# A change to a kernel

A Trainium2 kernel in Tile. Each change is traced through the code before it is run; then its result is given, and at the end why.

## The inputs

From the reference program:

~~~python
kernel_name = 'mk_prb_d1_jaxref_r4_a31bfd'
_drawn_inputs = setup_inputs
def setup_inputs(seed: int=0):
    np.random.seed(seed)
    _w = jnp.asarray
    def _L0_attn_setup():
        import jax, jax.numpy as jnp
        import numpy as np
        import math
        B, L, D_MODEL = (2, 512, 256)
        NUM_HEADS = 16
        FEATURE_DIM = 16
        HEAD_DIM = D_MODEL // NUM_HEADS
        EPS = 1e-12
        def taylor_exp(x):
            d = x.shape[-1]
            r2 = math.sqrt(2.0)
            rd = math.sqrt(d)
            rrd = math.sqrt(rd)
            x2 = (x[..., :, None] * x[..., None, :]).reshape(*x.shape[:-1], d * d) / r2
            ones = jnp.ones_like(x[..., :1])
            return jnp.concatenate([ones, x / rrd, x2 / rd], axis=-1)
        key = jax.random.key(seed)
        k0, k1, k2, k3, k4 = jax.random.split(key, 5)
        hidden_states = jax.random.normal(k0, (B, L, D_MODEL), dtype=jnp.float32)
        s = 1.0 / math.sqrt(D_MODEL)
        Wq = jax.random.normal(k1, (FEATURE_DIM * NUM_HEADS, D_MODEL), dtype=jnp.float32) * s
        Wk = jax.random.normal(k2, (FEATURE_DIM * NUM_HEADS, D_MODEL), dtype=jnp.float32) * s
        Wv = jax.random.normal(k3, (NUM_HEADS * HEAD_DIM, D_MODEL), dtype=jnp.float32) * s
        Wo = jax.random.normal(k4, (D_MODEL, NUM_HEADS * HEAD_DIM), dtype=jnp.float32) * s
        return {'hidden_states': hidden_states, 'Wq': Wq, 'Wk': Wk, 'Wv': Wv, 'Wo': Wo}
    _L0_attn_in = _L0_attn_setup()
    def _L0_ffn_setup():
        import jax, jax.numpy as jnp
        import numpy as np
        E = 8
        TOP_K = 2
        DIM = 256
        HID = 512
        key = jax.random.key(seed)
        k1, k2, k3, k4, k5 = jax.random.split(key, 5)
        s = 0.02
        x = jax.random.normal(k1, (2, 512, DIM), dtype=jnp.float32)
        Wg = jax.random.normal(k2, (DIM, E), dtype=jnp.float32) * s
        W1 = jax.random.normal(k3, (E, DIM, HID), dtype=jnp.float32) * s
        W2 = jax.random.normal(k4, (E, DIM, HID), dtype=jnp.float32) * s
        W3 = jax.random.normal(k5, (E, HID, DIM), dtype=jnp.float32) * s
        return {'x': x, 'Wg': Wg, 'W1': W1, 'W2': W2, 'W3': W3}
    _L0_ffn_in = _L0_ffn_setup()
    _d = {'L0_attn_hidden_states': _L0_attn_in['hidden_states'], 'L0_attn_Wq': _L0_attn_in['Wq'], 'L0_attn_Wk': _L0_attn_in['Wk'], 'L0_attn_Wv': _L0_attn_in['Wv'], 'L0_attn_Wo': _L0_attn_in['Wo'], 'L0_ffn_Wg': _L0_ffn_in['Wg'], 'L0_ffn_W1': _L0_ffn_in['W1'], 'L0_ffn_W2': _L0_ffn_in['W2'], 'L0_ffn_W3': _L0_ffn_in['W3']}
    _x0 = _d['L0_attn_hidden_states']
    _d['L0_attn_hidden_states'] = jax.random.normal(jax.random.fold_in(jax.random.key(seed), 1), (8, 512, 256), dtype=_x0.dtype)
    del _x0
    return _d
def setup_inputs(seed=0):
    import zlib
    import numpy as np
    out = dict(_drawn_inputs(seed))
    spreads = {}
    factors = {'L0_ffn_Wg': 3.884, 'L0_ffn_W1': 3.387, 'L0_ffn_W2': 3.356, 'L0_ffn_W3': 3.354}
    for name, (base, spread) in spreads.items():
        noise = np.random.default_rng([zlib.crc32(name.encode()), seed]).standard_normal(out[name].shape)
        drawn = base * np.exp(spread * noise) if base else spread * noise
        out[name] = jnp.asarray(drawn.astype(out[name].dtype))
    for name, factor in factors.items():
        out[name] = (out[name] * factor).astype(out[name].dtype)
    return out
~~~

## The kernel

This version passes the check below.

~~~python
from contextlib import ExitStack
import concourse.bass as bass
import concourse.tile as tile
from concourse import mybir
from concourse.masks import make_identity
from concourse._compat import with_exitstack
F32 = mybir.dt.float32
FR = mybir.dt.float32r
BF = mybir.dt.bfloat16
I32 = mybir.dt.int32
AF = mybir.ActivationFunctionType
ALU = mybir.AluOpType
AX = mybir.AxisListType
PSUM = bass.MemoryType.PSUM
B, L, D = 8, 512, 256
NH, HD = 16, 16
NT = B * L
NTILE = NT // 128
E, HID = 8, 512
GRP = 384
CAP = 3 * GRP
VW = NH * (HD + 1) + 16
EPS_LN = 1e-5
EPS_DEN = 1e-12
@with_exitstack
def kernel_body(
    ctx: ExitStack,
    tc: tile.TileContext,
    x: bass.AP,
    wqT: bass.AP,
    wkT: bass.AP,
    wvT: bass.AP,
    woT: bass.AP,
    wg: bass.AP,
    w1: bass.AP,
    w2: bass.AP,
    w3: bass.AP,
    out: bass.AP,
    cap: int = CAP,
):
    nc = tc.nc
    ngrp = cap // GRP
    nslot = E * cap
    nrows = nslot + 128
    xf = x.rearrange("b l c -> (b l) c")
    of = out.rearrange("b l c -> (b l) c")
    qd = tc.dram_tile([B, 2, 2, HD, 8, L], F32, name="qd")
    kd = tc.dram_tile([B, 2, HD, 2, 8, L], F32, name="kd")
    vd = tc.dram_tile([B, 128, 4, VW], F32, name="vd")
    yd = tc.dram_tile([B, 4, 128, L], F32, name="yd")
    zd = tc.dram_tile([B, NH, L], F32, name="zd")
    xa = tc.dram_tile([NT, D], F32, name="xa")
    xs = tc.dram_tile([nrows, D], F32, name="xs")
    ys = tc.dram_tile([nrows, D], F32, name="ys")
    wvd = tc.dram_tile([NT, E], F32, name="wvd")
    const = ctx.enter_context(tc.tile_pool(name="const", bufs=1))
    work = ctx.enter_context(ExitStack())
    att = work.enter_context(tc.tile_pool(name="att", bufs=2))
    ps = work.enter_context(tc.tile_pool(name="ps", bufs=2, space=PSUM))
    def ps_sc():
        return ps.tile([128, 512], F32, tag="sc", name="sc", bufs=4)
    def ps_av():
        return ps.tile([128, 512], F32, tag="av", name="av", bufs=2)
    def ps_ms():
        return ps.tile([128, 512], F32, tag="ms", name="ms", bufs=2)
    ident = const.tile([128, 128], F32, name="ident")
    make_identity(nc, ident)
    mask = const.tile([128, 128], F32, name="mask")
    nc.gpsimd.memset(mask, 1.0)
    nc.gpsimd.affine_select(
        mask, mask, pattern=[[1, 128]], compare_op=ALU.is_ge, fill=0.0, base=0, channel_multiplier=-1
    )
    trif = const.tile([128, 128], F32, name="trif")
    nc.vector.tensor_tensor(trif, mask, ident, ALU.subtract)
    tri = const.tile([128, 128], BF, name="tri")
    nc.vector.tensor_copy(tri, trif)
    ones = const.tile([128, 128], BF, name="ones")
    nc.gpsimd.memset(ones, 1.0)
    rowm = const.tile([128, 1], F32, name="rowm")
    nc.vector.tensor_reduce(rowm, ident[:, 16:128:32], AX.X, ALU.add)
    dcon = const.tile([128, B, 4], F32, name="dcon")
    for i in range(4):
        nc.gpsimd.memset(dcon[:, :, i : i + 1], 128.0 * i + 2.0 * EPS_DEN)
    nc.vector.tensor_scalar(dcon, dcon, rowm, None, ALU.mult)
    trash_i = const.tile([128, 1], I32, name="trash_i")
    nc.gpsimd.iota(trash_i, pattern=[[0, 1]], base=nslot, channel_multiplier=1)
    trash = const.tile([128, 1], F32, name="trash")
    nc.vector.tensor_copy(trash, trash_i)
    ew = const.tile([128, E], F32, name="ew")
    eoff = const.tile([128, E], F32, name="eoff")
    for e in range(E):
        nc.gpsimd.memset(ew[:, e : e + 1], float(E - e))
        nc.gpsimd.memset(eoff[:, e : e + 1], float(e * cap))
    zero = const.tile([128, 1024], F32, name="zero")
    nc.gpsimd.memset(zero, 0.0)
    z0 = 0
    while z0 < nrows:
        n = min(512, nrows - z0)
        nc.sync.dma_start(
            xs[z0 : z0 + n].rearrange("(p r) c -> p (r c)", p=128), zero[:, : n * 2]
        )
        z0 += n
    nc.sync.dma_start(ys[nslot:nrows], zero[:, :D])
    woh = const.tile([128, 2, D], FR, name="woh")
    wol = const.tile([128, 2, D], FR, name="wol")
    carry = const.tile([128, 4, B, 4], F32, name="carry")
    wsel = const.tile([128, NTILE, 2], F32, name="wsel")
    loc = const.tile([128, NTILE, 2], I32, name="loc")
    flag = const.tile([128, 1], I32, name="flag")
    def layernorm(pool, xt, xn, n):
        st = pool.tile([128, n, 6], F32, tag="st", name="st")
        mv = pool.tile([128, n, 2], F32, tag="mv", name="mv")
        for t in range(n):
            nc.vector.bn_stats(st[:, t, :], xt[:, t, :])
        for t in range(n):
            nc.vector.bn_aggr(mv[:, t, :], st[:, t, :])
        ve = pool.tile([128, n], F32, tag="ve", name="ve")
        nc.vector.tensor_scalar(ve, mv[:, :, 1], EPS_LN, None, ALU.add)
        sd = pool.tile([128, n], F32, tag="sd", name="sd")
        nc.scalar.activation(sd, ve, AF.Sqrt)
        r0 = pool.tile([128, n], F32, tag="r0", name="r0")
        nc.vector.reciprocal(r0, sd)
        t0 = pool.tile([128, n], F32, tag="t0", name="t0")
        nc.vector.tensor_tensor(t0, r0, r0, ALU.mult)
        nc.vector.tensor_tensor(t0, t0, ve, ALU.mult)
        nc.vector.tensor_scalar(t0, t0, -0.5, 1.5, ALU.mult, ALU.add)
        nc.vector.tensor_tensor(r0, r0, t0, ALU.mult)
        for t in range(n):
            nc.vector.tensor_scalar(
                xn[:, t, :], xt[:, t, :], mv[:, t, 0:1], r0[:, t : t + 1], ALU.subtract, ALU.mult
            )
    def split(hi, lo, src):
        nc.scalar.copy(hi, src)
        nc.vector.tensor_tensor(lo, src, hi.bitcast(F32), ALU.subtract)
    def mm3(acc, pairs):
        n = len(pairs)
        for i, (l, r) in enumerate(pairs):
            nc.tensor.matmul(acc, lhsT=l, rhs=r, start=i == 0, stop=i == n - 1)
    p0 = tc.tile_pool(name="p0", bufs=2)
    p0p = p0.__enter__()
    def load_split(src, rows, cols, hi, lo, name):
        raw = p0p.tile([128, rows, cols], F32, tag="wraw", name=name, bufs=2)
        nc.sync.dma_start(raw, src.rearrange("(k p) o -> p k o", p=128))
        nc.scalar.copy(hi, raw)
        nc.vector.tensor_tensor(lo, raw, hi.bitcast(F32), ALU.subtract)
        return raw
    wvg_h = p0p.tile([128, 2, D + E], FR, name="wvg_h", bufs=1)
    wvg_l = p0p.tile([128, 2, D + E], FR, name="wvg_l", bufs=1)
    wv_raw = load_split(wvT, 2, D, wvg_h[:, :, :D], wvg_l[:, :, :D], "wv_raw")
    wvp = p0p.tile([128, 2, 4, 128], F32, name="wvp", bufs=1)
    nc.gpsimd.memset(wvp, 0.0)
    for k in range(2):
        nc.gpsimd.tensor_copy(
            wvp[:, k].rearrange("p g (r s) -> p (g r) s", s=32)[:, :, :HD],
            wv_raw[:, k].rearrange("p (h d) -> p h d", d=HD),
        )
    load_split(wg, 2, E, wvg_h[:, :, D:], wvg_l[:, :, D:], "wg_raw")
    wqh = p0p.tile([128, 2, D], FR, name="wqh", bufs=1)
    wql = p0p.tile([128, 2, D], FR, name="wql", bufs=1)
    load_split(wqT, 2, D, wqh, wql, "wq_raw")
    wkh = p0p.tile([128, 2, D], FR, name="wkh", bufs=1)
    wkl = p0p.tile([128, 2, D], FR, name="wkl", bufs=1)
    load_split(wkT, 2, D, wkh, wkl, "wk_raw")
    load_split(woT, 2, D, woh, wol, "wo_raw")
    xn = p0p.tile([128, NTILE, D], F32, name="xn", bufs=1)
    lg = p0p.tile([128, NTILE, E], F32, name="lg", bufs=1)
    xsum = p0p.tile([128, 2, B, 4], F32, name="xsum", bufs=1)
    nc.gpsimd.memset(xsum, 0.0)
    for b in range(B):
        xt = p0p.tile([128, 4, D], F32, tag="xt", name="xt")
        nc.sync.dma_start(xt, x[b].rearrange("(t p) c -> p t c", p=128))
        layernorm(p0p, xt, xn[:, 4 * b : 4 * b + 4, :], 4)
        xh = p0p.tile([128, 2, L], FR, tag="xh", name="xh")
        xl = p0p.tile([128, 2, L], FR, tag="xl", name="xl")
        for k in range(2):
            pt = ps_sc()
            for t in range(4):
                nc.tensor.transpose(
                    pt[:, 128 * t : 128 * t + 128], xn[:, 4 * b + t, 128 * k : 128 * k + 128], ident
                )
            split(xh[:, k, :], xl[:, k, :], pt)
            nc.vector.tensor_reduce(
                xsum[:, k, b, 1:4], pt[:, : 3 * 128].rearrange("p (i n) -> p i n", n=128), AX.X, ALU.add
            )
        vst = p0p.tile([128, 4, VW], F32, tag="vst", name="vst")
        nc.gpsimd.memset(vst, 1.0)
        for t in range(4):
            pv = ps_ms()[:, : D + E]
            tk = slice(128 * t, 128 * t + 128)
            mm3(
                pv,
                [
                    (a[:, k, tk], w[:, k, :])
                    for k in range(2)
                    for a, w in ((xh, wvg_h), (xh, wvg_l), (xl, wvg_h))
                ],
            )
            nc.scalar.copy(
                vst[:, t, : NH * (HD + 1)].rearrange("p (h s) -> p h s", s=HD + 1)[:, :, :HD],
                pv[:, :D].rearrange("p (h d) -> p h d", d=HD),
            )
            nc.vector.tensor_copy(lg[:, 4 * b + t, :], pv[:, D:])
        nc.sync.dma_start(vd[b], vst)
        for wh, wl, dst, isq in ((wqh, wql, qd, True), (wkh, wkl, kd, False)):
            for j in range(2):
                pq = ps_sc()
                cs = slice(128 * j, 128 * j + 128)
                mm3(
                    pq,
                    [
                        (w[:, k, cs], a[:, k, :])
                        for k in range(2)
                        for w, a in ((wh, xh), (wh, xl), (wl, xh))
                    ],
                )
                qs = p0p.tile([128, 2, L], FR, tag="qs", name="qs", bufs=3)
                split(qs[:, 0, :], qs[:, 1, :], pq)
                if isq:
                    nc.sync.dma_start(dst[b, j].rearrange("a d p n -> (d p) a n"), qs.bitcast(F32))
                else:
                    for a in range(2):
                        nc.sync.dma_start(dst[b, j, :, a], qs[:, a, :].bitcast(F32))
    for i in range(2):
        nc.vector.tensor_tensor(
            xsum[:, :, :, i + 2], xsum[:, :, :, i + 2], xsum[:, :, :, i + 1], ALU.add
        )
    pc = ps_ms()
    for g in range(4):
        for k in range(2):
            nc.tensor.matmul(
                pc[:, 32 * g : 32 * g + 32],
                lhsT=wvp[:, k, g, :],
                rhs=xsum[:, k].rearrange("p b i -> p (b i)"),
                start=k == 0,
                stop=k == 1,
            )
    nc.vector.tensor_tensor(
        carry.rearrange("p g b i -> p g (b i)"),
        pc[:, :128].rearrange("p (g s) -> p g s", g=4),
        dcon.rearrange("p b i -> p (b i)").unsqueeze(1).to_broadcast([128, 4, 32]),
        ALU.add,
    )
    S3 = [128, NTILE, E]
    def rt(name, shape=S3, dt=F32):
        return p0p.tile(shape, dt, name=name, tag=name, bufs=1)
    def bc_e(t):
        return t.unsqueeze(2).to_broadcast(S3)
    def bc_t(t):
        return t.unsqueeze(1).to_broadcast(S3)
    tmp = rt("tmp")
    tmx = rt("tmx", [128, NTILE])
    v = [rt("v1", [128, NTILE]), rt("v2", [128, NTILE])]
    M = [rt("M1"), rt("M2")]
    lg2 = rt("lg2")
    for s in range(2):
        cur = lg if s == 0 else lg2
        nc.vector.tensor_reduce(v[s], cur, AX.X, ALU.max)
        nc.vector.tensor_tensor(tmp, cur, bc_e(v[s]), ALU.is_equal)
        nc.vector.tensor_tensor(tmp, tmp, bc_t(ew), ALU.mult)
        nc.vector.tensor_reduce(tmx, tmp, AX.X, ALU.max)
        nc.vector.tensor_tensor(M[s], tmp, bc_e(tmx), ALU.is_equal)
        if s == 0:
            nc.vector.scalar_tensor_tensor(lg2, M[0], -3.0e38, lg, ALU.mult, ALU.add)
    sel = rt("sel", S3, BF)
    nc.vector.tensor_tensor(sel, M[0], M[1], ALU.add)
    selr = sel.rearrange("p t e -> p (t e)")
    pr = ps_ms()
    nc.tensor.matmul(pr[:, : NTILE * E], lhsT=tri, rhs=selr, start=True, stop=True)
    pt_ = ps_ms()
    nc.tensor.matmul(pt_[:, : NTILE * E], lhsT=ones, rhs=selr, start=True, stop=True)
    sa = rt("sa")
    sb = rt("sb")
    nc.vector.memset(sa[:, 0:1, :], 0.0)
    nc.vector.tensor_copy(
        sa[:, 1:, :], pt_[:, : (NTILE - 1) * E].rearrange("p (t e) -> p t e", e=E)
    )
    tot = rt("tot", [128, E])
    cur, nxt = sa, sb
    d = 1
    while d < NTILE:
        nc.vector.tensor_copy(nxt[:, :d, :], cur[:, :d, :])
        nc.vector.tensor_tensor(nxt[:, d:, :], cur[:, d:, :], cur[:, : NTILE - d, :], ALU.add)
        cur, nxt = nxt, cur
        d *= 2
    nc.vector.tensor_tensor(
        tot, cur[:, NTILE - 1, :], pt_[:, (NTILE - 1) * E : NTILE * E], ALU.add
    )
    rank = rt("rank")
    nc.vector.tensor_tensor(
        rank, pr[:, : NTILE * E].rearrange("p (t e) -> p t e", e=E), cur, ALU.add
    )
    ovf = rt("ovf")
    nc.vector.tensor_scalar(ovf, rank, float(cap), None, ALU.is_ge)
    slot = rt("slot")
    nc.vector.tensor_tensor(slot, rank, bc_t(eoff), ALU.add)
    nc.vector.tensor_scalar(slot, slot, trash, None, ALU.subtract)
    novf = rt("novf")
    nc.vector.tensor_scalar(novf, ovf, -1.0, 1.0, ALU.mult, ALU.add)
    nc.vector.tensor_tensor(slot, slot, novf, ALU.mult)
    nc.vector.tensor_scalar(slot, slot, trash, None, ALU.add)
    locf = rt("locf", [128, NTILE, 2])
    for s in range(2):
        nc.vector.tensor_tensor(tmp, slot, M[s], ALU.mult)
        nc.vector.tensor_reduce(locf[:, :, s], tmp, AX.X, ALU.add)
    nc.vector.tensor_copy(loc, locf)
    ex = rt("ex", [128, NTILE])
    nc.vector.tensor_tensor(ex, v[1], v[0], ALU.subtract)
    nc.scalar.activation(ex, ex, AF.Exp)
    rd = rt("rd", [128, NTILE])
    nc.vector.tensor_scalar(rd, ex, 1.0, None, ALU.add)
    nc.vector.reciprocal(rd, rd)
    nc.vector.tensor_tensor(ex, ex, rd, ALU.mult)
    wk_ = [rd, ex]
    wov = rt("wov")
    for s in range(2):
        nc.vector.tensor_tensor(tmp, M[s], novf, ALU.mult)
        nc.vector.tensor_reduce(tmx, tmp, AX.X, ALU.add)
        nc.vector.tensor_tensor(wsel[:, :, s], tmx, wk_[s], ALU.mult)
    nc.vector.tensor_tensor(tmp, M[0], bc_e(wk_[0]), ALU.mult)
    nc.vector.tensor_tensor(wov, M[1], bc_e(wk_[1]), ALU.mult)
    nc.vector.tensor_tensor(wov, wov, tmp, ALU.add)
    nc.vector.tensor_tensor(wov, wov, ovf, ALU.mult)
    nc.sync.dma_start(wvd.rearrange("(t p) e -> p t e", p=128), wov)
    nc.vector.tensor_reduce(tmx[:, 0:1], tot, AX.X, ALU.max)
    nc.vector.tensor_scalar(tmx[:, 0:1], tmx[:, 0:1], float(cap), float(NTILE), ALU.is_gt, ALU.mult)
    nc.vector.tensor_copy(flag, tmx[:, 0:1])
    for t in range(NTILE):
        for s in range(2):
            ins = nc.gpsimd.indirect_dma_start(
                out=xs,
                out_offset=bass.IndirectOffsetOnAxis(ap=loc[:, t, s : s + 1], axis=0),
                in_=xn[:, t, :],
                in_offset=None,
            ).ins
            if t or s:
                tc.declare_no_dep(ins, group="dispatch", reason="slots are distinct")
            tc.add_to_no_dep_group("dispatch", ins)
    p0.__exit__(None, None, None)
    def attention(b):
        vt = att.tile([128, 4, VW], F32, tag="vt", name="vt")
        nc.sync.dma_start(vt, vd[b])
        for g in range(4):
            qt = att.tile([128, 2 * L], FR, tag="qt", name="qt", bufs=2)
            kt = att.tile([128, 2 * L], FR, tag="kt", name="kt", bufs=2)
            nc.sync.dma_start(
                qt.bitcast(F32),
                qd[b, :, :, :, 2 * g : 2 * g + 2, :]
                .rearrange("j a d p n -> (j a d) (p n)")
                .unsqueeze(1)
                .to_broadcast([64, 2, 2 * L]),
            )
            for j in range(2):
                for a in range(2):
                    o = 64 * j + 32 * a
                    nc.sync.dma_start(
                        kt[o : o + 32].bitcast(F32),
                        kd[b, j, :, :, 2 * g : 2 * g + 2, :].rearrange("d a p n -> (d a) (p n)"),
                    )
            pav = ps_av()
            for i in range(4):
                w = L - 128 * i
                n0 = min(128 * i, L - 256)
                A = att.tile([128, 4, w], F32, tag="A", name="A", bufs=4)
                for r in range(4):
                    p, j = r // 2, r % 2
                    o = 64 * j
                    psc = ps_sc()
                    nc.tensor.matmul(
                        psc[:, : L - n0],
                        lhsT=kt[o : o + 64, p * L + 128 * i : p * L + 128 * i + 128],
                        rhs=qt[o : o + 64, p * L + n0 : p * L + L],
                        start=True,
                        stop=True,
                    )
                    nc.scalar.activation(
                        A[:, r, :], psc[:, 128 * i - n0 : L - n0], AF.Square, bias=1.0, scale=0.25
                    )
                nc.vector.scalar_tensor_tensor(
                    A[:, :, :128],
                    A[:, :, :128],
                    1.0,
                    mask.unsqueeze(1).to_broadcast([128, 4, 128]),
                    ALU.add,
                    ALU.mult,
                )
                for r in range(4):
                    h = 4 * g + r
                    nc.tensor.matmul(
                        pav[32 * r : 32 * r + 32, 128 * i : L],
                        lhsT=vt[:, i, (HD + 1) * h : (HD + 1) * h + 32],
                        rhs=A[:, r, :],
                        start=i == 0,
                        stop=i == 3,
                    )
            av = att.tile([128, 4, 128], F32, tag="avs", name="avs")
            nc.vector.tensor_tensor(
                av,
                pav.rearrange("p (i n) -> p i n", n=128),
                carry[:, g, b, :].unsqueeze(2).to_broadcast([128, 4, 128]),
                ALU.add,
            )
            nc.sync.dma_start(yd[b, g], av.rearrange("p i n -> p (i n)"))
        den = att.tile([128, 64], F32, tag="den", name="den")
        yh4 = yd[b].rearrange("g (r s) n -> (g r) s n", s=32)
        nc.sync.dma_start(den, yh4[:, HD, :].rearrange("h (q n) -> h q n", n=64))
        nc.vector.reciprocal(den, den)
        nc.sync.dma_start(zd[b].rearrange("h (q n) -> (h q) n", n=64), den)
        yh = att.tile([128, 2, L], FR, tag="yh", name="yh", bufs=1)
        yl = att.tile([128, 2, L], FR, tag="yl", name="yl", bufs=1)
        for f in range(2):
            yn = att.tile([128, L], F32, tag="yn", name="yn")
            nc.sync.dma_start(yn, yh4[8 * f : 8 * f + 8, :HD, :])
            zn = att.tile([128, L], F32, tag="zn", name="zn")
            nc.sync.dma_start(
                zn, zd[b, 8 * f : 8 * f + 8, :].unsqueeze(1).to_broadcast([8, HD, L])
            )
            nc.gpsimd.tensor_tensor(yn, yn, zn, ALU.mult)
            split(yh[:, f, :], yl[:, f, :], yn)
        xr = att.tile([128, 4, D], F32, tag="xr", name="xr", bufs=1)
        nc.sync.dma_start(xr, x[b].rearrange("(t p) c -> p t c", p=128))
        for t in range(4):
            tk = slice(128 * t, 128 * t + 128)
            po = ps_ms()[:, :D]
            mm3(
                po,
                [
                    (a[:, f, tk], w[:, f, :])
                    for f in range(2)
                    for a, w in ((yh, woh), (yh, wol), (yl, woh))
                ],
            )
            nc.vector.tensor_tensor(xr[:, t, :], po, xr[:, t, :], ALU.add)
        nc.sync.dma_start(
            xa[L * b : L * b + L].rearrange("(t p) c -> p t c", p=128), xr
        )
    moe = work.enter_context(tc.tile_pool(name="moe", bufs=2))
    def weights(e):
        res = []
        for src, k, cols in ((w1[e], 2, HID), (w2[e], 2, HID), (w3[e], 4, D)):
            raw = moe.tile([128, 1024], F32, tag="raw", name="raw", bufs=2)
            nc.sync.dma_start(
                raw.rearrange("p (k o) -> p k o", k=k), src.rearrange("(k p) o -> p k o", p=128)
            )
            hi = moe.tile([128, 1024], FR, tag="whi", name="whi", bufs=5)
            lo = moe.tile([128, 1024], FR, tag="wlo", name="wlo", bufs=5)
            nc.vector.tensor_copy(hi, raw)
            nc.gpsimd.tensor_tensor(lo, raw, hi.bitcast(F32), ALU.subtract)
            res.append(
                (hi.rearrange("p (k o) -> p k o", k=k), lo.rearrange("p (k o) -> p k o", k=k))
            )
        return res
    def expert_group(e, gi, ws):
        (w1h, w1l), (w2h, w2l), (w3h, w3l) = ws
        base = e * cap + gi * GRP
        xr = moe.tile([128, 3, D], F32, tag="xsr", name="xsr")
        nc.sync.dma_start(xr, xs[base : base + GRP].rearrange("(t p) c -> p t c", p=128))
        xh = moe.tile([128, 2, GRP], FR, tag="xsh", name="xsh")
        xl = moe.tile([128, 2, GRP], FR, tag="xsl", name="xsl")
        for k in range(2):
            pt = ps_ms()
            for t in range(3):
                nc.tensor.transpose(
                    pt[:, 128 * t : 128 * t + 128], xr[:, t, 128 * k : 128 * k + 128], ident
                )
            split(xh[:, k, :], xl[:, k, :], pt[:, :GRP])
        ph = moe.tile([128, 4, GRP], FR, tag="ph", name="ph")
        pl = moe.tile([128, 4, GRP], FR, tag="pl", name="pl")
        for m in range(4):
            cs = slice(128 * m, 128 * m + 128)
            acc = []
            for wh, wl in ((w1h, w1l), (w2h, w2l)):
                pp = ps_sc()[:, :GRP]
                mm3(
                    pp,
                    [
                        (w[:, k, cs], a[:, k, :])
                        for k in range(2)
                        for w, a in ((wh, xh), (wh, xl), (wl, xh))
                    ],
                )
                acc.append(pp)
            sh = moe.tile([128, GRP], F32, tag="sh", name="sh")
            nc.scalar.activation(sh, acc[0], AF.Silu)
            nc.vector.tensor_tensor(sh, acc[1], sh, ALU.mult)
            nc.scalar.copy(ph[:, m, :], sh)
            nc.gpsimd.tensor_tensor(pl[:, m, :], sh, ph[:, m, :].bitcast(F32), ALU.subtract)
        yo = moe.tile([128, 3, D], F32, tag="yo", name="yo")
        for t in range(3):
            tk = slice(128 * t, 128 * t + 128)
            py = ps_ms()[:, :D]
            mm3(
                py,
                [
                    (a[:, m, tk], w[:, m, :])
                    for m in range(4)
                    for a, w in ((ph, w3h), (ph, w3l), (pl, w3h))
                ],
            )
            nc.scalar.copy(yo[:, t, :], py)
        nc.sync.dma_start(ys[base : base + GRP].rearrange("(t p) c -> p t c", p=128), yo)
    def combine(b):
        xr = moe.tile([128, 4, D], F32, tag="cx", name="cx")
        nc.sync.dma_start(xr, xa[L * b : L * b + L].rearrange("(t p) c -> p t c", p=128))
        for t in range(4):
            for s in range(2):
                yg = moe.tile([128, D], F32, tag="yg", name="yg", bufs=4)
                nc.gpsimd.indirect_dma_start(
                    out=yg,
                    out_offset=None,
                    in_=ys,
                    in_offset=bass.IndirectOffsetOnAxis(ap=loc[:, 4 * b + t, s : s + 1], axis=0),
                )
                nc.vector.scalar_tensor_tensor(
                    xr[:, t, :], yg, wsel[:, 4 * b + t, s : s + 1], xr[:, t, :], ALU.mult, ALU.add
                )
        nc.sync.dma_start(of[L * b : L * b + L].rearrange("(t p) c -> p t c", p=128), xr)
    for b in range(4):
        attention(b)
    for e in range(E):
        ws = weights(e)
        for gi in range(ngrp):
            expert_group(e, gi, ws)
        if e == 3:
            attention(4)
    for b in range(4):
        combine(b)
    for b in range(5, B):
        attention(b)
    for b in range(4, B):
        combine(b)
    work.close()
    op = ctx.enter_context(tc.tile_pool(name="op", bufs=2))
    ops = ctx.enter_context(tc.tile_pool(name="ops", bufs=2, space=PSUM))
    nt = nc.values_load(flag[0:1, 0:1], min_val=0, max_val=NTILE)
    with tc.For_i(0, nt, 1) as it:
        rows = bass.ds(it * 128, 128)
        xt = op.tile([128, 1, D], F32, name="oxt")
        nc.sync.dma_start(xt[:, 0, :], xf[rows, :])
        wo_ = op.tile([128, E], F32, name="owv")
        nc.sync.dma_start(wo_, wvd[rows, :])
        acc = op.tile([128, D], F32, name="oacc")
        nc.sync.dma_start(acc, of[rows, :])
        xo = op.tile([128, 1, D], F32, name="oxn")
        layernorm(op, xt, xo, 1)
        xT = op.tile([128, 2, 128], F32, name="oxT")
        pt = ops.tile([128, 2, 128], F32, tag="opt", name="opt")
        for k in range(2):
            nc.tensor.transpose(pt[:, k, :], xo[:, 0, 128 * k : 128 * k + 128], ident)
        nc.vector.tensor_copy(xT, pt)
        for e in range(E):
            wt = []
            for src, k, cols in ((w1[e], 2, HID), (w2[e], 2, HID), (w3[e], 4, D)):
                w = op.tile([128, k, cols], F32, tag=f"ow{len(wt)}", name="ow")
                nc.sync.dma_start(w, src.rearrange("(k p) o -> p k o", p=128))
                wt.append(w)
            po = op.tile([128, 4, 128], F32, tag="opo", name="opo")
            for m in range(4):
                pp = []
                for w in wt[:2]:
                    q = ops.tile([128, 128], F32, tag="oph", name="oph", bufs=4)
                    for k in range(2):
                        nc.tensor.matmul(
                            q,
                            lhsT=w[:, k, 128 * m : 128 * m + 128],
                            rhs=xT[:, k, :],
                            start=k == 0,
                            stop=k == 1,
                        )
                    pp.append(q)
                nc.scalar.activation(po[:, m, :], pp[0], AF.Silu)
                nc.vector.tensor_tensor(po[:, m, :], pp[1], po[:, m, :], ALU.mult)
            py = ops.tile([128, D], F32, tag="opy", name="opy")
            for m in range(4):
                nc.tensor.matmul(
                    py, lhsT=po[:, m, :], rhs=wt[2][:, m, :], start=m == 0, stop=m == 3
                )
            nc.vector.scalar_tensor_tensor(
                acc, py, wo_[:, e : e + 1], acc, ALU.mult, ALU.add
            )
        nc.sync.dma_start(of[rows, :], acc)
def kernel(**inputs):
    import numpy as np
    import concourse.bacc as bacc
    from concourse.bass_utils import run_bass_kernel_spmd
    a = {k: np.asarray(v) for k, v in inputs.items()}
    def heads(w):
        return w.T.reshape(D, 8, 2, HD).transpose(0, 2, 3, 1).reshape(D, D)
    data = {
        "x": a["L0_attn_hidden_states"],
        "wqT": heads(a["L0_attn_Wq"]),
        "wkT": heads(a["L0_attn_Wk"]),
        "wvT": a["L0_attn_Wv"].T,
        "woT": a["L0_attn_Wo"].T,
        "wg": a["L0_ffn_Wg"],
        "w1": a["L0_ffn_W1"],
        "w2": a["L0_ffn_W2"],
        "w3": a["L0_ffn_W3"],
    }
    nc = bacc.Bacc("TRN2", target_bir_lowering=False, num_devices=1)
    arrays, args = {}, []
    for name, arr in data.items():
        arr = np.ascontiguousarray(arr)
        arrays[f"in_{name}"] = arr
        args.append(
            nc.dram_tensor(f"in_{name}", arr.shape, mybir.dt.from_np(arr.dtype), kind="ExternalInput").ap()
        )
    o = nc.dram_tensor("out_0", (B, L, D), F32, kind="ExternalOutput").ap()
    with tile.TileContext(nc) as tc:
        kernel_body(tc, *args, o)
    r = run_bass_kernel_spmd(nc, [arrays], core_ids=[0])
    return r.results[0]["out_0"]
~~~

## The check

Each version is built for the chip and then run in the instruction-level simulator with its race detector on. The run must end, and the outputs must be finite and agree with the reference within bounds. A version can fail by a data race, a semaphore race, a deadlock, NaN or inf, wrong values, a read of memory that it has not written, or a refusal by the build. The simulator fills memory that was never written with NaN and refuses most reads of bytes that still belong to an earlier tile. Tile gives a tile its slot at its first write; tiles of one tag take their slots in the order in which the code first writes them, while other ready work may be reordered; a deadlock over slots is found when the kernel is built. The race detector takes semaphore waits and drains, with what follows from them, as order. Queue order serves between TensorE's matmuls and transposes, except in the row-tile case below; on another engine it does not order a compute instruction's write after an earlier compute instruction's read, whatever the distance. It also counts as data races, when nothing orders them, two engines on one PSUM bank and 32-partition quadrant, reads included; two matmuls from different row tiles of one tiling mode into one bank and quadrant; and two Pool instructions in which different Q7 cores both read or both write the same 16 partitions, the cores being counted from each operand's start partition. A wait on an engine's compute instruction covers its earlier compute instructions. Most reads of SBUF or PSUM bytes last written under another tensor's name are refused, padding included.

## Change 1, to the kernel above

~~~diff
--- before.py
+++ after.py
@@ -18,7 +18,7 @@
 NTILE = NT // 128
 E, HID = 8, 512
 GRP = 384
-CAP = 3 * GRP
+CAP = 2 * GRP
 VW = NH * (HD + 1) + 16
 EPS_LN = 1e-5
 EPS_DEN = 1e-12
~~~

### Trace

1. The single hunk changes `CAP` from `3 * GRP` = 1152 to `2 * GRP` = 768. It touches `ngrp` (3 to 2), `nslot` (9216 to 6144), `nrows` (9344 to 6272), the DRAM tiles `xs` and `ys`, the zeroing loop, `trash_i`, `eoff`, `ovf`, `flag`, `base` in `expert_group`, and through `flag` the trip count `nt` of the final `For_i`. SBUF and PSUM tile shapes stay.

2. Zeroing of `xs`. `n = min(512, nrows - z0)` gives twelve trips of 512 up to 6144 and a last trip of 128 rows, read from `zero[:, :256]`. That is one row of 256 per partition, so shapes agree. `ys[nslot:nrows]` is 128 rows from `zero[:, :D]`.

3. Coverage of `ys`. `base = e * cap + gi * GRP` runs 0, 384 for e=0; 3072, 3456 for e=4; 5376, 5760 for e=7, ending at 6144 = `nslot`. Every row `combine` can gather has a writer.

4. Is the overflow loop now entered? `sel` holds 2 × 4096 = 8192 assignments, and 8 × 768 = 6144 slots exist. Some expert must exceed 768, so `is_gt float(cap)` times `NTILE` gives `flag` = 32 with certainty. At least 2048 assignments overflow. Before, the mean load of 1024 sat below 1152, so `nt` was probably 0 and the loop body may never have executed.

5. Slots. `slot = (rank + eoff - trash) * novf + trash` gives `e*768 + rank` ≤ 6143 for kept entries and `6144 + p` ≤ 6271 for overflowed ones. All are in bounds and exact in fp32.

6. Are the scatter destinations still distinct? Each `indirect_dma_start(out=xs, ... loc[:, t, s])` has unique indices within itself, since trash rows differ by partition. Across the 64 DMAs they are not unique. With 2048 or more overflowed entries over 128 trash rows, each row is written about 16 times by different `(t, s)`. Ranks grow with t, so for a load near 1024 the overflow starts near t = 24 and fills t = 25..31 almost entirely. For example, (t=30, s=0) and (t=31, s=0) both write row 6144 + p, bytes 1024 wide, with different data.

7. What orders those writes? `tc.declare_no_dep(ins, group="dispatch", reason="slots are distinct")` removes the write-after-write edge between every dispatch DMA and the earlier ones. All read `loc` and `xn`, both complete beforehand, so no data dependency chains them. The Trainium skill, "DMA: Bandwidth & Descriptors", states that one queue or engine does not order two DMAs and that only the completion semaphore does. The stated reason is now false, and two DRAM writes to the same bytes have no requested order. The semaphore assignment the builder emits is not printed. Reuse of DMA semaphores might order distant pairs, but neighbouring tiles t and t+1, and s=0 and s=1 of a doubly overflowed token, collide directly. How `declare_no_dep` is seen by the race detector is also not printed; the check as described accepts only waits and drains as order.

8. Does the trash content reach the output? `expert_group` reads `xs` only below 6144. `combine` gathers the zeroed `ys` trash rows, and `wsel` is multiplied by `novf`, so the contribution is 0 × 0. The values are unharmed; the fault of step 7 is the unordered access itself.

9. The loop body, it = 0, 16, 31: `rows` are 0..127, 2048..2175, 3968..4095. `xf` is an input, `wvd` is written by `nc.sync.dma_start(wvd..., wov)`, and `of` by `combine`. Row t*128+p matches the `(t p)` layout of `wvd`. `wov` holds the gate weight times `ovf`, the complement of `wsel`, so each assignment counts once. `layernorm(op, xt, xo, 1)` recomputes `xn` from x, the same source the dispatch used.

10. PSUM in the loop: `opt` 2 + `oph` 4 + `opy` 2 = 8 banks, after `work.close()` frees `ps`. Each `q` and `py` group opens with `start=k == 0` or `start=m == 0` in its own tile. The two transposes into `pt` overwrite disjoint columns. Each `q` is read by one engine: `pp[0]` by ScalarE, `pp[1]` by VectorE. Matmul operands are F32, so precision is not reduced. No value fault appears here, though a runtime fault in this rarely executed body remains possible.

11. Weighing. Overflow is certain by counting, and overlapping writes to the trash rows of `xs` follow with certainty, with their ordering edge removed by `declare_no_dep`. They occur in phase 0, before any loop-body fault could show. A pass would need the detector to honour the declaration or miss the index-dependent overlap. The forecast is a data race on `xs` rows 6144..6271.

Verdict before the run: it fails with a data race (chance of passing: 36 in 100).

### Result

The version failed with a data race.

~~~text
RaceCondition: Single-core race (core 0)
WRITE(xs_63) without proper synchronization with prior op WRITE(xs_63) that updates DMASW6_49 to 96, but this WRITE only waited on DMASW6_49 >= 80. Both are SDMA packets (numbered per (queue, engine) ring, over the whole run, in the order their producers registered them): prior is packet #46 on SWDGE queue 0 (qPoolDynamic) engine 3; current is packet #47 on SWDGE queue 0 (qPoolDynamic) engine 3: same ring (engine 3), but no packet from #46 up to (not including) #47 carries DMB or WB, and a bit on the later packet itself orders nothing before it. Remedy: DMB or WB on the earlier packet (or one  [cut]
Prior Instruction I-1449 :  PL DMACopy wait:S[DMASW6_49]>=80 out=[dt.float32@xs_63_set:[[256, 6272], [1, 256]]] in=[dt.float32@xn_174_set+5888:[[8192, 128], [1, 256]], dt.int32@loc_139_set+46:[[64, 128], [1, 1]], R[Pool_last_index_1447]] queue=qPoolDynamic mode=Copy oob_is_err=True cce_op=AluOpType.bypass single_packet=False ant_dge_precooked=False  update:S[DMASW6_49]+=16
Current Instruction I-1452 :  PL DMACopy wait:S[DMASW7_49]>=80 out=[dt.float32@xs_63_set:[[256, 6272], [1, 256]]] in=[dt.float32@xn_174_set+5888:[[8192, 128], [1, 256]], dt.int32@loc_139_set+47:[[64, 128], [1, 1]], R[Pool_last_index_1450]] queue=qPoolDynamic mode=Copy oob_is_err=True cce_op=AluOpType.bypass single_packet=False ant_dge_precooked=False  update:S[DMASW7_49]+=16
~~~

## Trying a fix

Steps 6 and 7 found it. Offsets `xn`+5888 and `loc`+46/+47 make I-1449 and I-1452 t=23, s=0 and s=1. The current write waited on DMASW6_49 only to 80; the prior raises it to 96. Removing the exemption restores that missing wait.

~~~diff
--- before.py
+++ after.py
@@ -327,13 +327,10 @@
     for t in range(NTILE):
         for s in range(2):
-            ins = nc.gpsimd.indirect_dma_start(
+            nc.gpsimd.indirect_dma_start(
                 out=xs,
                 out_offset=bass.IndirectOffsetOnAxis(ap=loc[:, t, s : s + 1], axis=0),
                 in_=xn[:, t, :],
                 in_offset=None,
-            ).ins
-            if t or s:
-                tc.declare_no_dep(ins, group="dispatch", reason="slots are distinct")
-            tc.add_to_no_dep_group("dispatch", ins)
+            )
     p0.__exit__(None, None, None)
     def attention(b):
~~~

Each scatter names all of `xs` as its output, so Tile should make each of the 64 writes wait for its predecessor's full completion, whatever rows `loc` holds. No tile or space is added, and the chain has no cycle. The remaining risk is the overflow loop, now entered for 32 trips and possibly hiding a second fault; its indexing, weights and eight PSUM banks look consistent, so a pass is likely. Chance of passing: 84 in 100.

The patched version passed the check.

The patched version passed in the simulator and was not run on a chip. That bears out the forecast that Tile orders the 64 scatters once the exemption is gone. The patch cures the fault but adds more order than needed: scatters of kept entries, whose rows are distinct, now wait as well. `CAP` = 768 stays. The overflow loop showed no second fault.

## Why change 1 failed

Two DMA writes to the same bytes need order between them, and a shared queue and engine does not give it. The message reports that the later write did not wait for the earlier one's full count, and names barrier bits on the earlier packet as a remedy. By the Trainium skill, "DMA: Bandwidth & Descriptors", those bits are set inside the descriptor generators, so the order that a kernel's author has is the wait on the completion semaphore, which `declare_no_dep` took away here. At `CAP` = 1152 the mean load of 1024 likely left no two overflows on one row (loads not printed).

Only the checker objects: `expert_group` reads `xs` below 6144 and `combine` gathers `ys`, so the raced rows are never read (chip not run).

The trace in hindsight. Steps 6 and 7 decided it and hold. Step 7 named the reported case, "s=0 and s=1 of a doubly overflowed token"; that pair writes identical data, unlike step 6's example. Step 7 rested on unprinted semaphore assignment and detector handling; the message settles the semaphores for this pair and shows that the declaration does not excuse the overlap. Step 4's earlier `nt` of 0 was a guess and stays open. Step 10's doubt about the loop body is answered in the simulator only: the patched version keeps `cap` = 768 and that body, and passes.

To carry over. When a capacity constant shrinks, recount whether the overflow path becomes possible or certain, and retest every `declare_no_dep` claim of distinct scatter destinations against the indices that overflowed entries receive, across DMAs as well as within one.
